# A change to a kernel

A Trainium2 kernel in raw Bass. Each change is traced through the code before it is run; then its result is given, and at the end why.

## The inputs

The reference program's inputs, by name, type and shape:

~~~text
x: float32 [16, 64, 256]
ctx_768: float32 [16, 1024, 192]
L0_xattn_Wq: float32 [256, 256]
L0_xattn_bq: float32 [256]
L0_xattn_Wk: float32 [256, 192]
L0_xattn_bk: float32 [256]
L0_xattn_Wv: float32 [256, 192]
L0_xattn_bv: float32 [256]
L0_attn_w_qkv: float32 [256, 768]
L0_attn_ln_w: float32 [256]
L0_attn_w_proj: float32 [256, 256]
L0_ffn_gate_w: float32 [8, 256]
L0_ffn_w1: float32 [8, 256, 704]
L0_ffn_w2: float32 [8, 704, 256]
L0_ffn_w3: float32 [8, 256, 704]
L0_ffn_sw1: float32 [256, 384]
L0_ffn_sw2: float32 [384, 256]
L0_ffn_sw3: float32 [256, 384]
L1_xattn_Wq: float32 [256, 256]
L1_xattn_bq: float32 [256]
L1_xattn_Wkv: float32 [512, 192]
L1_xattn_bkv: float32 [512]
L1_xattn_Wo: float32 [256, 256]
L1_xattn_bo: float32 [256]
L1_attn_attention_mask: int32 [4, 512]
L1_attn_ln_attn_g: float32 [256]
L1_attn_ln_attn_b: float32 [256]
L1_attn_Wq: float32 [256, 256]
L1_attn_bq: float32 [256]
L1_attn_Wk: float32 [256, 256]
L1_attn_bk: float32 [256]
L1_attn_Wv: float32 [256, 256]
L1_attn_bv: float32 [256]
L1_attn_ln_conv_g: float32 [256]
L1_attn_ln_conv_b: float32 [256]
L1_attn_conv_w: float32 [256, 64, 4]
L1_attn_conv_b: float32 [256]
L1_attn_ln_boom_g: float32 [256]
L1_attn_ln_boom_b: float32 [256]
L1_attn_Wb: float32 [1024, 256]
L1_attn_bb: float32 [1024]
L1_attn_Wu: float32 [256, 1024]
L1_attn_bu: float32 [256]
L1_ffn_router_W: float32 [256, 8]
L1_ffn_router_b: float32 [8]
L1_ffn_W1: float32 [8, 256, 1024]
L1_ffn_b1: float32 [8, 1024]
L1_ffn_W2: float32 [8, 1024, 256]
L1_ffn_b2: float32 [8, 256]
L2_xattn_Wq: float32 [256, 512]
L2_xattn_Wk: float32 [192, 512]
L2_xattn_Wv: float32 [192, 512]
L2_xattn_Wo: float32 [512, 256]
L2_xattn_bo: float32 [256]
L2_attn_theta_log: float32 [128]
L2_attn_nu_log: float32 [128]
L2_attn_gamma_log: float32 [128]
L2_attn_B_re: float32 [128, 256]
L2_attn_B_im: float32 [128, 256]
L2_attn_C_re: float32 [256, 128]
L2_attn_C_im: float32 [256, 128]
L2_attn_D: float32 [256]
L2_ffn_Wg: float32 [256, 8]
L2_ffn_bg: float32 [8]
L2_ffn_W1: float32 [8, 256, 1024]
L2_ffn_W2: float32 [8, 256, 1024]
L2_ffn_W3: float32 [8, 1024, 256]
L3_xattn_Wq: float32 [256, 512]
L3_xattn_Wk: float32 [192, 512]
L3_xattn_Wv: float32 [192, 512]
L3_xattn_Wo: float32 [512, 256]
L3_xattn_bo: float32 [256]
L3_attn_in_proj_w: float32 [256, 1024]
L3_attn_conv_w: float32 [512, 1, 3]
L3_attn_conv_b: float32 [512]
L3_attn_x_proj_w: float32 [512, 544]
L3_attn_dt_proj_w: float32 [512, 512]
L3_attn_dt_proj_b: float32 [512]
L3_attn_out_proj_w: float32 [512, 256]
L3_attn_A_log: float32 [512, 16]
L3_attn_D_param: float32 [512]
L3_ffn_k0: bool [512, 1024]
L3_ffn_k1: bool [1024, 1024]
L3_ffn_k2: bool [1024, 256]
L3_ffn_s0: float32 []
L3_ffn_s1: float32 []
L3_ffn_s2: float32 []
~~~

## The kernel

This version passes the check below. Parts that the changes do not touch are left out, as marked.

~~~python
import concourse.bass as bass
from concourse import mybir
from contextlib import ExitStack
F32 = mybir.dt.float32
F32R = mybir.dt.float32r
U8 = mybir.dt.uint8
I32 = mybir.dt.int32
ALU = mybir.AluOpType
ACT = mybir.ActivationFunctionType
AX = mybir.AxisListType
P = 128
B, S, D = 16, 64, 256
T = B * S
NT = T // P
DC = D // P
SK, CC = 1024, 192
C1 = CC - P
KT = SK // P
HALF = 512
HT = NT // 2
EPS = 1e-5
# ... lines 22 to 32 stand in the diff
        self.gathered = [nc.alloc_semaphore(f"rows_gathered_{n}") for n in range(len(LANDINGS))]
# ... lines 34 to 38 left out
        self.slots_gathered = [nc.alloc_semaphore(f"slots_gathered_{n}") for n in range(len(LANDINGS))]
        self.slots_gathered_early = [nc.alloc_semaphore(f"early_slots_gathered_{n}") for n in range(2)]
        self.far = nc.alloc_semaphore("weights_of_later_stages")
# ... lines 42 to 51 left out
        for to, source in loads:
# ... lines 53 to 57 left out
class Stage:
    def __init__(self, chip):
        self.chip, self.nc = chip, chip.nc
        self.mine = list(chip.sets[chip.stages % 2])
        self.other = chip.sets[(chip.stages + 1) % 2]
        self.first = chip.stages == 0
        chip.stages += 1
        self.stack = ExitStack()
# ... lines 66 to 70 left out
    def sbuf(self, *shape, dtype=F32):
        self.chip.names = n = self.chip.names + 1
        return self.stack.enter_context(self.nc.sbuf_tensor(f"buf{n}", list(shape), dtype))
    def psum(self, *shape):
        self.chip.names = n = self.chip.names + 1
        return self.stack.enter_context(self.nc.psum_tensor(f"acc{n}", list(shape), F32))
    def sems(self, n):
        return [self.mine.pop() for _ in range(n)]
# ... lines 79 to 81 left out
        return self.stack.enter_context(self.nc.Block(no_gpsimd_drain=True))
# ... lines 83 to 87 left out
class Chain:
    def __init__(self, eng, sem, base=0):
        self.eng, self.sem, self.base, self.n = eng, sem, base, 0
    def link(self, ins):
        self.n += 1
        ins.then_inc(self.sem, 1)
        self.eng.wait_ge(self.sem, self.base + self.n)
class Statistics:
    def __init__(self, chip, st, src, twice=False, ahead=False):
        self.src, self.twice, self.n, self.ahead = src, twice, chip.norm, ahead
        self.measured, self.rooted = st.sems(2)
        self.raw = st.sbuf(P, NT, 6)
    def tile(self, dve, j):
        n = self.n
        if self.ahead and j == NT - 1:
            return
        dve.bn_stats(self.raw[:, j, :], self.src[:, j, :]).then_inc(self.measured, 1)
        dve.wait_ge(self.measured, 2 * j + 1)
        dve.bn_aggr(n.mv[:, j, :], self.raw[:, j, :]).then_inc(self.measured, 1)
# ... lines 107 to 115 left out
        c.link(dve.scalar_tensor_tensor(out=n.shift[:, :], in0=n.mv[:, :, 0], scalar=-1.0, in1=n.rstd[:, :],
                                        op0=ALU.mult, op1=ALU.mult))
# ... lines 118 to 123 left out
    def root(self, act):
        n = self.n
        if self.ahead:
            act.wait_ge(self.measured, 2)
            act.activation(n.std[:, 0:1], n.mv[:, 0, 1:2], ACT.Sqrt, bias=n.eps[:, 0:1])
            return
        act.wait_ge(self.measured, 2 * NT)
        act.activation(n.std[:, :], n.mv[:, :, 1], ACT.Sqrt, bias=n.eps[:, 0:1]).then_inc(self.rooted, 1)
        if self.twice:
            act.wait_ge(self.measured, 2 * NT + 3)
            act.activation(n.std[:, :], n.var[:, :], ACT.Sqrt, bias=n.eps[:, 0:1]).then_inc(self.rooted, 1)
class Ahead:
    def __init__(self, chip, st, statistics, keep, tiles):
        self.chip, self.statistics, self.keep, self.tiles = chip, statistics, keep, tiles
        self.links = 0
        self.rooted, self.inverted, self.normed, self.turned = st.sems(4)
        chip.normed_tiles = tiles
    def normalise(self, pool, tiles):
        n, s, at = self.chip.norm, self.statistics, slice(tiles.start, tiles.stop)
        pool.wait_ge(s.measured, 2 * tiles.stop)
        c = Chain(pool, self.rooted, self.links)
        c.link(pool.tensor_scalar(n.spread[:, at], n.mv[:, at, 1], EPS, None, ALU.add))
        c.link(pool.tensor_tensor(n.rstd[:, at], n.spread[:, at], n.minus_half[:, at], ALU.pow))
        self.links += c.n
        for j in tiles:
            pool.tensor_scalar(self.keep[:, j, :], s.src[:, j, :], n.mv[:, j, 0:1], n.rstd[:, j:j + 1],
                               ALU.subtract, ALU.mult).then_inc(self.normed, 1)
    def wait_normed(self, eng):
        eng.wait_ge(self.normed, self.tiles)
    def root(self, act, j):
        n = self.chip.norm
        act.wait_ge(self.statistics.measured, 2 * j + 2)
        act.activation(n.std[:, j:j + 1], n.mv[:, j, 1:2], ACT.Sqrt, bias=n.eps[:, 0:1]).then_inc(self.rooted, 1)
# ... lines 157 to 160 left out
    def scale(self, pool):
        n, s = self.chip.norm, self.statistics
        for j in range(self.tiles):
            pool.wait_ge(self.inverted, j + 1)
            pool.tensor_scalar(self.keep[:, j, :], s.src[:, j, :], n.mv[:, j, 0:1], n.rstd[:, j:j + 1],
                               ALU.subtract, ALU.mult).then_inc(self.normed, 1)
# ... lines 167 to 172 left out
    def copy(self, act, acc, dst, gain=None):
        act.wait_ge(self.turned, 1)
        for c in range(DC):
            if gain is None:
# ... lines 177 to 182 stand in the diff
        self.spread, self.minus_half = sb(P, NT), sb(P, NT)
        self.var, self.std, self.rstd, self.shift, self.rstd2, self.shift2 = (sb(P, NT) for _ in range(6))
def idle_products(chip, pe, acc, n):
    for _ in range(n):
# ... lines 187 to 192 stand in the diff
    def wait(self, eng, h):
        if not self.first:
# ... lines 195 to 201 left out
def normed_jobs(chip, src, keep, dst, ident, jobs, loads=(), gain=None, twice=False, sets=(), setup=None, early=None,
                at=None, then=None, nbanks=4, also=None, stats=None, own=None, each_half=None, rest_at=None, ahead=None, both=False):
# ... lines 204 to 213 stand in the diff
        done = {"act": act_done, "dve": dve_done, "steps": steps, "act_steps": act_steps}
        early, then, at = early or {}, then or {}, at or {}
        statistics = Statistics(chip, st, stats, ahead=ahead is not None) if stats is not None else None
        next_norm = Ahead(chip, st, statistics, ahead, NT - 1) if ahead is not None else None
# ... lines 218 to 226 stand in the diff
                for c in range(DC):
                    ins = pe.transpose(turned[c][j // HT][:, tile(j % HT)], keep[:, j, tile(c)], ident[:, :])
# ... lines 229 to 237 left out
        for _, _, _, on, _ in jobs:
            counts[on] += 1
            turn.append(counts[on])
        if rest_at is None:
            rest_at = next((i for i, job in enumerate(jobs) if job[0]), len(jobs))
        block = st.block()
        def to(c, h):
# ... lines 245 to 253 left out
        def _(sync):
            st.clear_other_set(sync)
            chip.load_far(sync, loads)
            if also is not None:
# ... lines 258 to 266 stand in the diff
                dve.wait_ge(last_rooted, 1)
                dve.reciprocal(rstd[:, first:NT], n.std[:, first:NT]).then_inc(last_measured, 1)
                dve.wait_ge(last_measured, 3)
            for j in by_vector:
                dve.tensor_scalar(keep[:, j, :], src[:, j, :], n.mv[:, j, 0:1], rstd[:, j:j + 1],
                                  ALU.subtract, ALU.mult).then_inc(dve_normed, 1)
            for buffer, value in sets:
                dve.memset(buffer, value).then_inc(cleared, 1)
            if "dve" in early:
                early["dve"](dve)
            if first and both:
                dve.wait_ge(features_turned, HT)
                dve.tensor_copy(to(1, 1), source(1, 1)).then_inc(dve_copied, 1)
            for h in range(0 if first else 2):
                dve.wait_ge(features_turned, 4 * h + 4)
                if gain is None:
                    dve.tensor_copy(to(1, h), source(1, h)).then_inc(dve_copied, 1)
                else:
                    dve.tensor_scalar(to(1, h), source(1, h), gain[:, 0, 1:2], gain[:, 1, 1:2], ALU.mult, ALU.add
# ... lines 286 to 296 stand in the diff
                if on == "dve":
                    dve.wait_ge(filled, i + 1)
                    write(dve, banks[i % nbanks][rows(r), 0:w]).then_inc(dve_done, 1)
# ... lines 300 to 303 left out
            if statistics:
# ... lines 305 to 316 stand in the diff
                    copy_by_act(act, c, 1).then_inc(act_copied, 1)
            for h in range(0 if first else 2):
                act.wait_ge(features_turned, 4 * h + 4)
# ... lines 320 to 329 stand in the diff
                if on == "act":
                    act.wait_ge(filled, i + 1)
                    write(act, banks[i % nbanks][rows(r), 0:w]).then_inc(act_done, 1)
            if "act" in then:
                then["act"](act, done)
            if next_norm:
                next_norm.wait_normed(act)
# ... lines 337 to 372 left out
def matmul_jobs(chip, jobs, loads, setup=None, nbanks=6, then=None, stats=None, twice=False, ahead=(), also=None, first=None,
                between=None):
    nc = chip.nc
    with Stage(chip) as st:
        banks = [st.psum(P, HALF) for _ in range(nbanks)]
        loaded, prepared, filled, act_done, dve_done, steps, act_steps, pool_steps = st.sems(8)
# ... lines 379 to 381 left out
        for _, _, on, _ in jobs:
            counts[on] += 1
            turn.append(counts[on])
        statistics = Statistics(chip, st, stats, twice=twice) if stats is not None else None
# ... lines 386 to 462 left out
def halves(h):
    return slice(h * HALF, (h + 1) * HALF)
# ... lines 465 to 468 left out
    def __init__(self, chip, sb, w):
        self.chip = chip
        self.par, self.restart = sb(P, 3), sb(P, S)
        self.tmp, self.scratch = sb(P, 8), sb(P, 2, S)
        self.cos, self.sin = sb(P, S + 1), sb(P, S + 1)
        self.drive_cos, self.drive_sin, self.minus_cos, self.minus_sin = (sb(P, S) for _ in range(4))
        self.loads = [(self.par[:, n:n + 1], w["L2_attn_" + x]) for n, x in enumerate(("theta_log", "nu_log", "gamma_log"))
                      ] + [(self.restart[:, :], w["L2_attn_restart"].partition_broadcast(P))]
        self.theta, self.rate, self.gamma, self.size = (self.tmp[:, n:n + 1] for n in range(4))
        self.steps = 0
    def exponents(self, act):
        chip, par = self.chip, self.par
# ... lines 481 to 484 left out
        act.activation(self.size, self.rate, ACT.Exp, scale=-1.0).then_inc(chip.lam_ready, 1)
# ... lines 486 to 530 left out
        sb = buffers(chip, es)
# ... lines 532 to 534 left out
        back = [sb(P, T) for _ in range(4)]
# ... lines 536 to 609 left out
    views, at = [], 0
# ... lines 611 to 623 left out
    def sb(*shape, dtype=F32):
        chip.names = n = chip.names + 1
        return es.enter_context(chip.nc.sbuf_tensor(f"buf{n}", list(shape), dtype))
    return sb
def tile(j):
    return slice(j * P, (j + 1) * P)
# ... lines 630 to 632 left out
def binary_mlp(chip, X, xn, xnT, ident, w, front, ahead):
    F = 1024
# ... lines 635 to 637 left out
        sb = buffers(chip, es)
# ... lines 639 to 766 left out
def conv_pool_mlp(chip, X, xn, xnT, ident, w, front, ahead):
    K, F = 4, 1024
# ... lines 769 to 772 left out
        sb = buffers(chip, es)
# ... lines 774 to 908 left out
        normed_jobs(chip, H, xn, aT, ident, [], gain=gains[:, 1], stats=H, ahead=xn, own=pooled,
                    then={"act": lambda act, done: work["act"](act)})
        g = sb(P, FC, T)
        jobs = []
# ... lines 913 to 917 left out
        normed_jobs(chip, H, xn, aT, ident, jobs, gain=gains[:, 2], rest_at=2)
        jobs = []
# ... lines 920 to 926 left out
        matmul_jobs(chip, jobs, [], stats=X, ahead=ahead)
E = 8
def peeled(eng, n, first=1, last=0):
# ... lines 930 to 937 left out
    jobs = []
# ... lines 939 to 944 left out
    normed_jobs(chip, X, xn, xnT, ident, jobs, loads=loads, both=True, then={"dve": lambda dve, done: chip.wait_far(dve)})
class Choice:
    def __init__(self, sb, logits, K):
        self.logits, self.K = logits, K
        self.by_expert, self.all_by_expert, self.upto = sb(P, K, E, NT), sb(P, E, NT), sb(P, E, NT)
        self.picks = self.by_expert[:, :, :, :].rearrange("p k e j -> p k j e")
        self.both = self.all_by_expert[:, :, :].rearrange("p e j -> p j e")
        self.hit, self.rest, self.ex, self.place = (sb(P, NT, E) for _ in range(4))
        self.part, self.top, self.best = sb(P, K, NT, E), sb(P, NT), sb(P, NT)
# ... lines 954 to 993 left out
    def shift(self, dve):
# ... lines 995 to 998 left out
    def weigh(self, c, dve, scale, over_all):
        K = self.K
# ... lines 1001 to 1012 left out
TILES = 26
def routing_tables(sb, w, first_rows=False):
# ... lines 1015 to 1019 left out
def routed_experts(chip, X, xn, xnT, ident, logits, K, tables, width, gated, loads_of, ahead, shared=None):
    nc = chip.nc
    by_products = shared is None
    bias = not gated
# ... lines 1024 to 1027 left out
    with ExitStack() as es:
        sb = buffers(chip, es)
        choice = Choice(sb, logits, K)
        tiles, base, grid = sb(P, E), sb(P, E), sb(P, TILES * E)
        behind, lower, tile_rows, descending, ascending, restart = (tables[n] for n in (
            "behind", "lower", "tile_rows", "descending", "ascending", "restart"))
        ones, tile_expert, half = sb(P, P), sb(P, TILES), sb(1, 2)
        expert_int, rounds_int = sb(1, TILES, dtype=I32), sb(1, 2, dtype=I32)
        row, scale = sb(P, K, NT), sb(P, K, NT)
        row_int = sb(P, K, NT, dtype=I32)
        def place(c, dve, pos, count):
            g = grid[:, 0:E * E].rearrange("p (a b) -> p a b", b=E)
            square = [P, E, E]
            c.link(dve.tensor_tensor(g, count.unsqueeze(2).broadcast_to(square),
                                     tile_rows[:, 0:E].unsqueeze(1).broadcast_to(square), ALU.is_gt))
            c.link(dve.tensor_reduce(tiles[:, :], g, AX.X, ALU.add))
# ... lines 1044 to 1061 left out
        with Stage(chip) as st:
# ... lines 1063 to 1065 left out
            rows_in = [st.sbuf(P, D) for _ in range(2)]
# ... lines 1067 to 1073 stand in the diff
            acc_down = [st.psum(P, D) for _ in range(2)]
            acc_turn = st.psum(P, DC, P)
            acc_route = st.psum(P, HALF)
            acc_pos, acc_count = acc_route[:, 0:NT * E], acc_route[:, NT * E:NT * E + E]
            up_in, down_in, row_in, written = st.sems(2), st.sems(2), st.sems(2), st.sems(2)
            steps, ranked, numbered, placed, tabled, shifted, exp_done = st.sems(7)
            scattered, gathered = chip.scattered, chip.gathered
            sent, layer = chip.moved * NT * 16, chip.routed
            chip.moved += K
            chip.routed += 1
            (padded, turned, taken_ready, up_filled, silu_done, hid_ready, down_filled, given_ready,
             rest_filled, rest_done, first_added, added, earlier_written, all_written) = st.sems(14)
            n_up, n_down = (UP, 2 if last < P else 1) if gated else (UP, 2)
            if shared:
# ... lines 1088 to 1094 stand in the diff
            def rounds_of(eng):
# ... lines 1096 to 1100 left out
            def wait_past(eng, sem, value):
# ... lines 1102 to 1151 left out
            def _(pool):
                pool.wait_ge(chip.rows_cleared, 32)
                pool.wait_ge(placed, 1)
                for j in range(NT):
                    for k in range(K):
                        pool.indirect_dma_start(chip.sent_rows, bass.IndirectOffsetOnAxis(row_int[:, k, j:j + 1], axis=0),
                                                xn[:, j, :], None).then_inc(scattered, 16)
# ... lines 1159 to 1170 stand in the diff
            def _(pe):
# ... lines 1172 to 1235 left out
                for i in rounds(pe, count):
                    for x in range(2):
# ... lines 1238 to 1241 left out
                            take(1, 0, 1)
# ... lines 1243 to 1250 stand in the diff
                    act.wait_ge(turned, n + 1)
                    wait_past(act, up_filled, (n - 1) * M)
                    act.copy(taken[x][:, :, :], acc_turn[:, :, :]).then_inc(taken_ready, 1)
# ... lines 1254 to 1265 left out
                for i in rounds(act, count):
                    for x in range(2):
# ... lines 1268 to 1281 left out
                        if gated:
                            act.wait_ge(down_filled, n + 1)
                            wait_past(act, written[x], i * 16)
                            act.copy(given[x][:, :], acc_down[x][:, :]).then_inc(given_ready, 1)
                        act.wait_ge(given_ready, n + 1)
                        act.dma_start(chip.done[bass.ds(n, 1)].rearrange("o p d -> (o p) d"), given[x][:, :]
                                      ).then_inc(written[x], 16)
# ... lines 1289 to 1295 stand in the diff
# ... lines 1296 to 1322 left out
                if shared:
                    for n in range(3, 4 * MS, 2):
                        combine(n)
                    for j in range(NT):
                        dve.wait_ge(rest_filled, 4 * MS + j + 1)
                        dve.tensor_tensor(X[:, j, :], X[:, j, :], acc_up[j % RING][:, 0:D], ALU.add
                                          ).then_inc(rest_done, 1)
# ... lines 1330 to 1335 stand in the diff
                for i in rounds(dve, count):
                    for x in range(2):
# ... lines 1338 to 1344 left out
                        else:
# ... lines 1346 to 1348 left out
                            dve.tensor_tensor(given[x][:, :], acc_down[x][:, :], b_dn[x][:, :], ALU.add
                                              ).then_inc(given_ready, 1)
                if K == 2:
# ... lines 1352 to 1369 stand in the diff
# ... lines 1370 to 1375 left out
        sb = buffers(chip, es)
# ... lines 1377 to 1395 left out
        sb = buffers(chip, es)
# ... lines 1397 to 1409 left out
class FirstExperts:
    HID = 1024
    def __init__(self, chip, sb, w):
        self.chip, self.w = chip, w
        self.W1, self.W2 = ([sb(P, DC, self.HID) for _ in range(2)] for _ in range(2))
        self.W3 = [sb(P, self.HID // P, D) for _ in range(2)]
# ... lines 1416 to 1420 left out
def capacity_experts(chip, X, xn, xnT, ident, w, front, ahead):
# ... lines 1422 to 1427 left out
    K = 2
    RING = 4
    with ExitStack() as es:
        sb = buffers(chip, es)
        gate, gb = front
        logits = sb(P, NT, E)
        choice = Choice(sb, logits, K)
        spill = sb(P, NT, E)
        behind, ones, firsts = sb(P, P), sb(P, P), sb(P, 3 * E)
        descending, restart = sb(P, E), sb(P, E * NT)
        row, scale = sb(P, K, NT), sb(P, K, NT)
        to_int, from_int = sb(P, K, NT, dtype=I32), sb(P, K, NT, dtype=I32)
        first_rows = sb(P, 2, CAP)
        gate_products(chip, X, xn, xnT, ident, gate, gb, logits,
                      [(behind[:, :], w["behind"]), (firsts[:, :], w["firsts"].partition_broadcast(P)),
# ... lines 1443 to 1458 left out
        with Stage(chip) as st:
# ... lines 1460 to 1462 left out
# ... lines 1463 to 1469 stand in the diff
            acc_turn = st.psum(P, DC, HALF // 2)
            acc_back = st.psum(HC, 2, D)
            acc_pos = st.psum(P, HALF)[:, 0:NT * E]
            up_in, down_in, row_in, written, written_early = (st.sems(2) for _ in range(5))
# ... lines 1474 to 1480 stand in the diff
# ... lines 1481 to 1505 left out
            def _(pool):
                pool.wait_ge(chip.slots_cleared, 48)
                pool.wait_ge(placed, 1)
                for j in range(NT):
# ... lines 1510 to 1512 left out
                    if j % 2:
                        pool.wait_ge(scattered, 16 * K * (j + 1))
                pool.wait_ge(found, 1)
                for k in (1, 0):
                    for x in range(2):
                        if k:
                            pool.wait_ge(written_early[x], (E - x) // 2 * 16)
# ... lines 1520 to 1526 stand in the diff
            def _(pe):
# ... lines 1528 to 1558 left out
                for e in range(E):
# ... lines 1560 to 1584 left out
                    for c in range(DC):
                        for k in range(M):
                            if c == 0:
                                pe.wait_ge(hid_ready, e * M + k + 1)
                            ins = pe.matmul(acc_down[:, c, 0:CAP], W3[x][:, k, tile(c)], hid[:, k, :],
# ... lines 1590 to 1597 stand in the diff
                    act.wait_ge(turned, e + 1)
                    if e >= 2:
                        act.wait_ge(up_filled, (e - 1) * M)
                    act.copy(taken[e % 2][:, :, :], acc_turn[:, :, 0:CAP]).then_inc(taken_ready, 1)
# ... lines 1602 to 1609 left out
                for e in range(E):
                    for m in range(M):
# ... lines 1612 to 1615 left out
                        act.activation(sil[:, n % RING, :], acc_up[n % RING][:, 0, 0:CAP], ACT.Silu).then_inc(silu_done, 1)
# ... lines 1617 to 1621 left out
                    if e:
# ... lines 1623 to 1629 stand in the diff
                    dve.wait_ge(turned_back, e + 1)
                    if e >= 2:
# ... lines 1632 to 1651 stand in the diff
                choice.count_up(dve, restart[:, :]).then_inc(ranked, 1)
# ... lines 1653 to 1655 left out
                dve.tensor_copy(to_int[:, :, :], row[:, :, :]).then_inc(placed, 1)
# ... lines 1657 to 1668 left out
                dve.wait_ge(has_row_ready, 2 * NT)
# ... lines 1670 to 1675 stand in the diff
                    for m in range(M):
                        n = e * M + m
                        dve.wait_ge(silu_done, n + 1)
                        dve.tensor_tensor(hid[:, m, :], sil[:, n % RING, :], acc_up[n % RING][:, 1, 0:CAP], ALU.mult
                                          ).then_inc(hid_ready, 1)
# ... lines 1681 to 1689 stand in the diff
def one_head_xattn(chip, X, xn, xnT, ident, w, front, ahead):
    nc = chip.nc
    PAIRS, RING = NT, 4
    Wq, bq = front
    with ExitStack() as es:
        sb = buffers(chip, es)
# ... lines 1696 to 1720 left out
        jobs = []
# ... lines 1722 to 1726 left out
        normed_jobs(chip, X, xn, xnT, ident, jobs, also=load_pairs(1), loads=chip.phases.loads,
                    then={"dve": lambda dve, done: chip.wait_far(dve)})
        jobs = []
# ... lines 1730 to 1736 left out
        matmul_jobs(chip, jobs, [], first=chip.phases.exponents,
                    then={"pool": lambda pool, done: chip.phases.angle(pool)}, also=load_pairs(2))
# ... lines 1739 to 1872 left out
                def scale(p):
                    v = slice(p, p + 1)
                    dve.reciprocal(inverse[:, v], total[:, v]).then_inc(inverse_ready, 1)
                    dve.wait_ge(inverse_ready, p + 1)
                    dve.wait_ge(mixed_filled, p + 1)
                    if p:
                        dve.wait_ge(mixed_turned, p)
                    dve.tensor_scalar(mixed[:, :], acc_o, inverse[:, v], None, ALU.mult).then_inc(mixed_ready, 1)
                def add(p):
                    dve.wait_ge(y_filled, p + 1)
                    dve.tensor_tensor(X[:, p, :], X[:, p, :], acc_y[:, 0:D], ALU.add).then_inc(added, 1)
                    dve.wait_ge(added, p + 1)
                    statistics.tile(dve, p)
# ... lines 1886 to 1902 left out
        statistics = Statistics(chip, st, X)
# ... lines 1904 to 1936 left out
def attend_eight(chip, X, xn, xnT, q0, q1, Wv0, Wv1, Wo, bias, first, w, ident, ahead):
    nc = chip.nc
    HEADS = 8
    PAIRS = B * 2
# ... lines 1941 to 1960 left out
        statistics = Statistics(chip, st, X, ahead=True)
        next_norm = Ahead(chip, st, statistics, xn, NT - 1)
# ... lines 1963 to 2176 left out
            def add(g):
                if g == 0:
                    dve.wait_ge(biased, 1)
                dve.wait_ge(y_filled, g + 1)
                dve.tensor_tensor(X[:, g, :], X[:, g, :], acc_y, ALU.add).then_inc(added, 1)
                dve.wait_ge(added, g + 1)
                statistics.tile(dve, g)
# ... lines 2184 to 2199 left out
def eight_head_xattn(chip, X, xn, xnT, ident, w, Wq, ahead):
    HEADS, DH = 8, 64
    INNER = HEADS * DH
    MC = INNER // P
    with ExitStack() as es:
        sb = buffers(chip, es)
        q0, q1 = sb(P, B, HEADS, S), sb(P, B, HEADS, S)
        Wv0, Wv1, Wo, bias = sb(P, MC, P), sb(P, MC, P), sb(P, MC, D), sb(P, D)
# ... lines 2208 to 2256 left out
    HT = KT // 2
    with ExitStack() as es:
        sb = buffers(chip, es)
# ... lines 2260 to 2262 left out
        Wo, bias, bk, bv = sb(P, DC, D), sb(P, D), sb(P, DC), sb(P, DC)
        own, shift = sb(P, 2 * DH), sb(P, DC, 2)
# ... lines 2265 to 2273 left out
        jobs = []
# ... lines 2275 to 2537 left out
                def add(g):
                    if g == 0:
                        dve.wait_ge(biased, 1)
                    dve.wait_ge(y_filled, g + 1)
                    dve.tensor_tensor(X[:, g, :], X[:, g, :], acc_y, ALU.add).then_inc(added, 1)
                    dve.wait_ge(added, g + 1)
                    statistics.tile(dve, g)
# ... lines 2545 to 2570 left out
        sb = buffers(chip, es)
# ... lines 2572 to 2899 left out
        jobs = []
# ... lines 2901 to 2910 left out
        matmul_jobs(chip, jobs, [], stats=X, ahead=ahead,
                    between={1 + n: first_signs(n % DC, n // DC) for n in range(4)})
# ... lines 2913 to 2915 left out
def local_attention(chip, X, xn, xnT, ident, w, W, ahead):
    nc = chip.nc
    DH = 16
    GROUPS = NT
    with ExitStack() as es:
        sb = buffers(chip, es)
# ... lines 2922 to 2924 left out
        late = []
        with ExitStack() as inner:
# ... lines 2927 to 2963 left out
            def root(act, done):
                act.wait_ge(done["steps"], 4 * NT + 2)
                act.activation(std[:, :], ms[:, :], ACT.Sqrt).then_inc(done["act_steps"], 1)
# ... lines 2967 to 2975 left out
            for c in range(DC):
                chip.names += 1
                late.append(es.enter_context(nc.psum_tensor(f"acc{chip.names}", [P, HALF], F32)))
# ... lines 2979 to 3019 left out
        with Stage(chip) as st:
# ... lines 3021 to 3151 left out
            def _(dve):
# ... lines 3153 to 3162 left out
                def normalise(g):
                    t, n = blocks(probs[g % 3]), total[g % 2]
                    dve.wait_ge(exp_done, g + 1)
                    dve.tensor_reduce(n[:, :], t, AX.X, ALU.add).then_inc(summed, 1)
                    dve.wait_ge(summed, g + 1)
                    dve.reciprocal(n[:, :], n[:, :]).then_inc(inverted, 1)
                    dve.wait_ge(inverted, g + 1)
                    dve.tensor_tensor(t, t, n[:, :].unsqueeze(2).broadcast_to([P, 16, S]), ALU.mult).then_inc(normed, 1)
                def add(g):
                    dve.wait_ge(y_filled, g + 1)
                    dve.tensor_tensor(X[:, g, :], X[:, g, :], acc_y[:, 0:D], ALU.add).then_inc(added, 1)
                    dve.wait_ge(added, g + 1)
                    statistics.tile(dve, g)
# ... lines 3176 to 3183 left out
def program(nc, w, out, stages):
    chip = Chip(nc)
    with ExitStack() as es:
        X = es.enter_context(nc.sbuf_tensor("x_tokens", [P, NT, D], F32))
        xn = es.enter_context(nc.sbuf_tensor("xn_tokens", [P, NT, D], F32))
        xnT = es.enter_context(nc.sbuf_tensor("xn_features", [P, DC, T], F32))
        ident = es.enter_context(nc.sbuf_tensor("identity", [P, P], F32))
        zeros = chip.zeros = es.enter_context(nc.sbuf_tensor("zeros", [P, D], F32))
        chip.sent_rows = nc.dram_tensor("rows_sent", [TILES * P, D], F32, kind="Internal").ap()
        chip.done_rows = nc.dram_tensor("rows_done", [TILES * P, D], F32, kind="Internal").ap()
        slots = E * int(T / E * 1.25)
        chip.slots_sent = nc.dram_tensor("slots_sent", [slots + E * T, D], F32, kind="Internal").ap()
        chip.slots_done = nc.dram_tensor("slots_done", [slots + 1, D], F32, kind="Internal").ap()
# ... lines 3197 to 3202 stand in the diff
            own = {k[len(prefix):]: v for k, v in w.items() if k.startswith(prefix)}
            return {**own, "ctx": w["ctx"], "ctxT": w["ctxT"], "x": w["x"], "identity": w["identity"]}
        fronts = [FRONTS[s](chip, sub(s + "_")) for s in stages] + [((), [])]
        chip.first_loads = fronts[0][1]
        chip.ident = ident
        chip.out = out
# ... lines 3209 to 3356 left out
~~~

## The check

Each version is built for the chip and then run in the instruction-level simulator with its race detector on. The run must end, and the outputs must be finite and agree with the reference within bounds. A version can fail by a data race, a semaphore race, a deadlock, NaN or inf, wrong values, a read of memory that it has not written, or a refusal by the build. The simulator fills memory that was never written with NaN and refuses most reads of bytes that still belong to an earlier tile. The race detector takes semaphore waits and drains, with what follows from them, as order. Queue order serves between TensorE's matmuls and transposes, except in the row-tile case below; on another engine it does not order a compute instruction's write after an earlier compute instruction's read, whatever the distance. It also counts as data races, when nothing orders them, two engines on one PSUM bank and 32-partition quadrant, reads included; two matmuls from different row tiles of one tiling mode into one bank and quadrant; and two Pool instructions in which different Q7 cores both read or both write the same 16 partitions, the cores being counted from each operand's start partition. A wait on an engine's compute instruction covers its earlier compute instructions. Most reads of SBUF or PSUM bytes last written under another tensor's name are refused, padding included.

## Change 1, to the kernel above

~~~diff
--- before.py
+++ after.py
@@ -22,11 +22,12 @@
 LANDINGS = ((0, 1), (2, 3), (4, 5), (6,), (7,))
 LANDING = [n for n, tiles in enumerate(LANDINGS) for _ in tiles]
 class Chip:
-    SEMS = 32
+    SEMS = 36
     def __init__(self, nc):
         self.nc = nc
         self.sets = [[nc.alloc_semaphore(f"stage_{s}_{n}") for n in range(self.SEMS)] for s in range(2)]
         self.stages = self.names = self.normed_tiles = 0
+        self.late = None
         self.folded = nc.alloc_semaphore("residual_folded")
         self.rows_cleared = nc.alloc_semaphore("rows_cleared")
         self.scattered = nc.alloc_semaphore("rows_scattered")
@@ -177,6 +178,86 @@
                 act.copy(dst[:, c, halves(0)], acc(c))
             else:
                 act.activation(dst[:, c, halves(0)], acc(c), ACT.Identity, bias=gain[:, 1, c:c + 1], scale=gain[:, 0, c:c + 1])
+class FirstHalf:
+    def __init__(self, chip, st, statistics, keep, dst, banks):
+        self.chip, self.statistics, self.keep, self.dst, self.banks = chip, statistics, keep, dst, banks
+        self.scaled, self.by_act, self.by_dve, self.turned = st.sems(4)
+        chip.normed_tiles = HT
+    def scale(self, dve, x):
+        n, at = self.chip.norm, slice(2 * x, 2 * x + 2)
+        dve.wait_ge(self.statistics.rooted, x + 1)
+        c = Chain(dve, self.scaled, 2 * x)
+        c.link(dve.reciprocal(n.rstd[:, at], n.std[:, at]))
+        c.link(dve.scalar_tensor_tensor(out=n.shift[:, at], in0=n.mv[:, at, 0], scalar=-1.0, in1=n.rstd[:, at],
+                                        op0=ALU.mult, op1=ALU.mult))
+    def on_vector(self, dve, measure):
+        n, src = self.chip.norm, self.statistics.src
+        for j in range(HT - 1):
+            measure(j)
+        self.scale(dve, 0)
+        measure(HT - 1)
+        self.scale(dve, 1)
+        dve.tensor_scalar(self.keep[:, 2, :], src[:, 2, :], n.mv[:, 2, 0:1], n.rstd[:, 2:3], ALU.subtract, ALU.mult
+                          ).then_inc(self.by_dve, 1)
+        dve.wait_ge(self.turned, 1)
+        dve.tensor_copy(self.dst[:, 1, halves(0)], self.banks[1])
+    def on_scalar(self, act):
+        n, src = self.chip.norm, self.statistics.src
+        def root(x):
+            at = slice(2 * x, 2 * x + 2)
+            act.wait_ge(self.statistics.measured, 4 * x + 4)
+            act.activation(n.std[:, at], n.mv[:, at, 1], ACT.Sqrt, bias=n.eps[:, 0:1]).then_inc(self.statistics.rooted, 1)
+        def normalise(j):
+            act.activation(self.keep[:, j, :], src[:, j, :], ACT.Identity, bias=n.shift[:, j:j + 1], scale=n.rstd[:, j:j + 1]
+                           ).then_inc(self.by_act, 1)
+        root(0)
+        act.wait_ge(self.scaled, 2)
+        normalise(0)
+        normalise(1)
+        root(1)
+        act.wait_ge(self.scaled, 4)
+        normalise(3)
+        act.wait_ge(self.turned, 1)
+        act.copy(self.dst[:, 0, halves(0)], self.banks[0])
+    def on_tensor(self, pe):
+        for j, sem, value in ((0, self.by_act, 1), (1, self.by_act, 2), (2, self.by_dve, 1), (3, self.by_act, 3)):
+            pe.wait_ge(sem, value)
+            for c in range(DC):
+                ins = pe.transpose(self.banks[c][:, tile(j)], self.keep[:, j, tile(c)], self.chip.ident[:, :])
+        ins.then_inc(self.turned, 1)
+class LateRows:
+    def __init__(self, chip, landed):
+        self.chip, self.landed = chip, landed
+    def measure(self, dve, c, X, j):
+        chip, n = self.chip, self.chip.norm
+        dve.wait_ge(*self.landed(j))
+        c.link(dve.scalar_tensor_tensor(out=X[:, j, :], in0=chip.late_rows[:, j - HT, :], scalar=chip.late_scale[:, j - HT:j - HT + 1],
+                                        in1=X[:, j, :], op0=ALU.mult, op1=ALU.add))
+        c.link(dve.bn_stats(n.raw[:, :], X[:, j, :]))
+        c.link(dve.bn_aggr(n.mv[:, j, :], n.raw[:, :]))
+    def scale(self, dve, c, at):
+        n = self.chip.norm
+        c.link(dve.reciprocal(n.rstd[:, at], n.std[:, at]))
+        c.link(dve.scalar_tensor_tensor(out=n.shift[:, at], in0=n.mv[:, at, 0], scalar=-1.0, in1=n.rstd[:, at],
+                                        op0=ALU.mult, op1=ALU.mult))
+    def on_vector(self, dve, X, measured, rooted):
+        c = Chain(dve, measured)
+        for j in range(HT, NT - 1):
+            self.measure(dve, c, X, j)
+        dve.wait_ge(rooted, 1)
+        self.scale(dve, c, slice(HT, HT + 2))
+        self.measure(dve, c, X, NT - 1)
+        dve.wait_ge(rooted, 2)
+        self.scale(dve, c, slice(HT + 2, NT))
+    def on_scalar(self, act, measured, rooted, normalise):
+        n = self.chip.norm
+        for x, roots_at, scaled_at, tiles in ((0, 6, 11, (4, 5)), (1, 14, 16, (7,))):
+            at = slice(HT + 2 * x, HT + 2 * x + 2)
+            act.wait_ge(measured, roots_at)
+            act.activation(n.std[:, at], n.mv[:, at, 1], ACT.Sqrt, bias=n.eps[:, 0:1]).then_inc(rooted, 1)
+            act.wait_ge(measured, scaled_at)
+            for j in tiles:
+                normalise(j)
 class Norm:
     def __init__(self, sb):
         self.mv, self.eps, self.raw = sb(P, NT, 2), sb(P, 1), sb(P, 6)
@@ -187,6 +268,8 @@
         pe.matmul(acc[:, 0:D], chip.ident[:, :], chip.zeros[:, :], start=True, stop=True)
 BY_SCALAR = (1, 4, 6)
 BY_VECTOR = (0, 2, 3, 5, 7)
+LATE_BY_SCALAR = (4, 5, 7)
+LATE_BY_VECTOR = (6,)
 class Features:
     def __init__(self, first, both, dve_copied, act_copied):
         self.first, self.both, self.dve_copied, self.act_copied = first, both, dve_copied, act_copied
@@ -204,10 +287,15 @@
     nc = chip.nc
     n = chip.norm
     first, chip.normed_tiles = chip.normed_tiles, 0
+    late, chip.late = chip.late, None
     rstd, shift = (n.rstd2, n.shift2) if twice else (n.rstd, n.shift)
-    by_scalar, by_vector = ((), tuple(range(first, NT))) if first else (BY_SCALAR, BY_VECTOR)
+    by_scalar, by_vector = BY_SCALAR, BY_VECTOR
+    if late:
+        by_scalar, by_vector, both, nbanks = LATE_BY_SCALAR, LATE_BY_VECTOR, True, nbanks + DC
+    elif first:
+        by_scalar, by_vector = (), tuple(range(first, NT))
     with Stage(chip) as st:
-        turned = [[st.psum(P, HALF) for h in range(2)] for c in range(DC)]
+        turned = [[None if late and h == 0 else st.psum(P, HALF) for h in range(2)] for c in range(DC)]
         banks = [st.psum(P, HALF) for _ in range(nbanks)]
         (cleared, dve_normed, act_normed, features_turned, dve_copied, act_copied, prepared, filled, act_done, dve_done,
          steps, act_steps, last_measured, last_rooted) = st.sems(14)
@@ -218,9 +306,7 @@
         features = Features(first, both, dve_copied, act_copied)
         def turn_tiles(pe, tiles):
             for j in tiles:
-                if first and j >= first:
-                    pe.wait_ge(dve_normed, j - first + 1)
-                elif j in by_scalar:
+                if j in by_scalar:
                     pe.wait_ge(act_normed, by_scalar.index(j) + 1)
                 elif j in by_vector:
                     pe.wait_ge(dve_normed, by_vector.index(j) + 1)
@@ -258,9 +344,18 @@
                 also(sync)
             if "sync" in work:
                 work["sync"](sync)
+        def prepare(dve):
+            chain = Chain(dve, steps)
+            setup(dve, chain)
+            chain.link(dve.engine_nop())
+            dve.sem_inc(prepared, 1)
         @block.vector
         def _(dve):
-            if first:
+            if late:
+                if setup is not None:
+                    prepare(dve)
+                late.on_vector(dve, src, last_measured, last_rooted)
+            elif first:
                 dve.bn_stats(n.raw[:, :], src[:, NT - 1, :]).then_inc(last_measured, 1)
                 dve.wait_ge(last_measured, 1)
                 dve.bn_aggr(n.mv[:, NT - 1, :], n.raw[:, :]).then_inc(last_measured, 1)
@@ -286,11 +381,8 @@
                                       ).then_inc(dve_copied, 1)
                 if each_half is not None:
                     each_half(dve, h, turned, dve_copied, act_copied)
-            if setup is not None:
-                chain = Chain(dve, steps)
-                setup(dve, chain)
-                chain.link(dve.engine_nop())
-                dve.sem_inc(prepared, 1)
+            if setup is not None and not late:
+                prepare(dve)
             for i, (half, pairs, (r, w), on, write) in enumerate(jobs):
                 if i in at.get("dve", {}):
                     at["dve"][i](dve, done)
@@ -305,12 +397,17 @@
                 statistics.close(dve)
         @block.scalar
         def _(act):
-            if first:
-                act.wait_ge(last_measured, 2)
-                act.activation(n.std[:, first:NT], n.mv[:, first:NT, 1], ACT.Sqrt, bias=n.eps[:, 0:1]).then_inc(last_rooted, 1)
-            for j in by_scalar:
+            def normalise(j):
                 act.activation(keep[:, j, :], src[:, j, :], ACT.Identity, bias=shift[:, j:j + 1], scale=rstd[:, j:j + 1]
                                ).then_inc(act_normed, 1)
+            if late:
+                late.on_scalar(act, last_measured, last_rooted, normalise)
+            else:
+                if first:
+                    act.wait_ge(last_measured, 2)
+                    act.activation(n.std[:, first:NT], n.mv[:, first:NT, 1], ACT.Sqrt, bias=n.eps[:, 0:1]).then_inc(last_rooted, 1)
+                for j in by_scalar:
+                    normalise(j)
             def last_half():
                 act.wait_ge(features_turned, HT)
                 for c in range(1 if both else DC):
@@ -320,10 +417,10 @@
                 copy_by_act(act, 0, h).then_inc(act_copied, 1)
             if "act" in early:
                 early["act"](act)
-            if first and not jobs:
+            if first and not jobs or late:
                 last_half()
             for i, (half, pairs, (r, w), on, write) in enumerate(jobs):
-                if first and i == rest_at:
+                if first and not late and i == rest_at:
                     last_half()
                 if i in at.get("act", {}):
                     at["act"][i](act, done)
@@ -1067,7 +1164,7 @@
             taken = [st.sbuf(P, DC, P) for _ in range(2)]
             sil, hid = st.sbuf(P, RING, P), st.sbuf(P, M, P)
             given = [st.sbuf(P, D) for _ in range(2)]
-            back = st.sbuf(P, NT, K, D)
+            back, back_early = st.sbuf(P, HT, D), st.sbuf(P, NT, D) if K == 2 else None
             if by_products:
                 has_row, has_row_ready = st.sbuf(P, NT, P), st.sem()
             acc_up = [st.psum(P, HALF) for _ in range(RING)]
@@ -1088,7 +1185,11 @@
                 s1, s3, s2, hid_s = shared
                 MS = s2.shape[1]
                 gate_s = st.sbuf(P, RING, HALF)
-            statistics = Statistics(chip, st, X)
+            statistics = Statistics(chip, st, X, ahead=True)
+            next_norm = FirstHalf(chip, st, statistics, xn, xnT, [a[:, :] for a in acc_up[0:DC]])
+            def landed(j):
+                return gathered[LANDING[j]], 16 * len(LANDINGS[LANDING[j]]) * (layer + 1)
+            chip.late = LateRows(chip, landed)
             block = st.block()
             def up(x, u, m):
                 return acc_up[(x * M + m) % RING][:, u * P:(u + 1) * P]
@@ -1159,12 +1260,13 @@
                 if K == 2:
                     pool.wait_ge(earlier_written, 2)
                     for j in range(NT):
-                        pool.indirect_dma_start(back[:, j, 1, :], None, chip.done_rows,
+                        pool.indirect_dma_start(back_early[:, j, :], None, chip.done_rows,
                                                 bass.IndirectOffsetOnAxis(row_int[:, 1, j:j + 1], axis=0)
                                                 ).then_inc(chip.gathered_early[j // 4], 16)
                 pool.wait_ge(all_written, 1)
                 for j in range(NT):
-                    pool.indirect_dma_start(back[:, j, 0, :], None, chip.done_rows,
+                    to = back[:, j, :] if j < HT else chip.late_rows[:, j - HT, :]
+                    pool.indirect_dma_start(to, None, chip.done_rows,
                                             bass.IndirectOffsetOnAxis(row_int[:, 0, j:j + 1], axis=0)
                                             ).then_inc(gathered[LANDING[j]], 16)
             @block.tensor
@@ -1243,8 +1345,9 @@
                         else:
                             take(n + 1, i + x, 1 - x)
                             down_products(n, i, x)
-                pe.wait_ge(added, NT - 2)
-                idle_products(chip, pe, acc_down[0], 6)
+                pe.wait_ge(added, 2)
+                idle_products(chip, pe, acc_down[0], 5)
+                next_norm.on_tensor(pe)
             @block.scalar
             def _(act):
                 def take_out(n, x):
@@ -1289,7 +1392,7 @@
                 for x in range(2):
                     act.wait_ge(written[x], count * 16)
                 act.sem_inc(all_written, 1)
-                statistics.root(act)
+                next_norm.on_scalar(act)
             @block.vector
             def _(dve):
                 def combine(n):
@@ -1330,6 +1433,7 @@
                     dve.wait_ge(rest_done, 2 * MS + NT)
                 dve.wait_ge(exp_done, 1)
                 choice.weigh(c, dve, scale, True)
+                c.link(dve.tensor_copy(chip.late_scale[:, :], scale[:, 0, HT:NT]))
                 dve.wait_ge(tabled, 1)
                 silu_before = 2 * MS if shared else 0
                 count = rounds_of(dve)
@@ -1352,18 +1456,16 @@
                     for j in range(NT):
                         if j % 4 == 0:
                             dve.wait_ge(chip.gathered_early[j // 4], 64)
-                        dve.scalar_tensor_tensor(out=X[:, j, :], in0=back[:, j, 1, :], scalar=scale[:, 1, j:j + 1],
+                        dve.scalar_tensor_tensor(out=X[:, j, :], in0=back_early[:, j, :], scalar=scale[:, 1, j:j + 1],
                                                  in1=X[:, j, :], op0=ALU.mult, op1=ALU.add).then_inc(first_added, 1)
                     dve.wait_ge(first_added, NT)
-                for j in range(NT):
-                    g = LANDING[j]
-                    if j == LANDINGS[g][0]:
-                        dve.wait_ge(gathered[g], 16 * len(LANDINGS[g]) * (layer + 1))
-                    dve.scalar_tensor_tensor(out=X[:, j, :], in0=back[:, j, 0, :], scalar=scale[:, 0, j:j + 1],
+                def measure(j):
+                    dve.wait_ge(*landed(j))
+                    dve.scalar_tensor_tensor(out=X[:, j, :], in0=back[:, j, :], scalar=scale[:, 0, j:j + 1],
                                              in1=X[:, j, :], op0=ALU.mult, op1=ALU.add).then_inc(added, 1)
                     dve.wait_ge(added, j + 1)
                     statistics.tile(dve, j)
-                statistics.close(dve)
+                next_norm.on_vector(dve, measure)
 SHARED = 384
 def shared_and_routed_front(chip, w):
     gate, s1, s3, s2 = front_views(chip, (DC, E), (DC, SHARED), (DC, SHARED), (SHARED // P, D))
@@ -1463,7 +1565,7 @@
             sil, hid = st.sbuf(P, RING, CAP), st.sbuf(P, M, CAP)
             out = st.sbuf(P, DC, CAP)
             given = [st.sbuf(HC, 2, D) for _ in range(2)]
-            back = st.sbuf(P, NT, K, D)
+            back, back_early = st.sbuf(P, HT, D), st.sbuf(P, NT, D)
             has_row, has_row_ready = [st.sbuf(P, NT, CAP) for _ in range(2)], st.sem()
             acc_up = [st.psum(P, 2, HALF // 2) for _ in range(RING)]
             acc_down = st.psum(P, DC, HALF // 2)
@@ -1474,7 +1576,11 @@
             scattered, gathered = chip.slots_scattered, chip.slots_gathered
             (turned, taken_ready, up_filled, silu_done, hid_ready, down_filled, out_ready, turned_back, given_ready,
              added, steps, ranked, numbered, placed, found, shifted, exp_done) = st.sems(17)
-            statistics = Statistics(chip, st, X)
+            statistics = Statistics(chip, st, X, ahead=True)
+            next_norm = FirstHalf(chip, st, statistics, xn, xnT, [a.rearrange("p u r -> p (u r)") for a in acc_up[0:DC]])
+            def landed(j):
+                return gathered[LANDING[j]], 16 * len(LANDINGS[LANDING[j]])
+            chip.late = LateRows(chip, landed)
             sent = chip.slots_sent[0:SLOTS].rearrange("(e s p) d -> e p s d", s=2, p=HC)
             done = chip.slots_done[0:SLOTS].rearrange("(e s p) d -> e p s d", s=2, p=HC)
             early = chip.slots_early[0:SLOTS - CAP].rearrange("(e s p) d -> e p s d", s=2, p=HC)
@@ -1520,7 +1626,8 @@
                         else:
                             pool.wait_ge(written[x], E // 2 * 16)
                     for j in range(NT):
-                        pool.indirect_dma_start(back[:, j, k, :], None, (chip.slots_done, chip.slots_early)[k],
+                        to = back_early[:, j, :] if k else back[:, j, :] if j < HT else chip.late_rows[:, j - HT, :]
+                        pool.indirect_dma_start(to, None, (chip.slots_done, chip.slots_early)[k],
                                                 bass.IndirectOffsetOnAxis(from_int[:, k, j:j + 1], axis=0)
                                                 ).then_inc(chip.slots_gathered_early[j // 4] if k else gathered[LANDING[j]], 16)
             @block.tensor
@@ -1590,8 +1697,9 @@
                                             start=(k == 0), stop=(k == M - 1))
                     ins.then_inc(down_filled, 1)
                 give(E - 1)
-                pe.wait_ge(added, 2 * NT - 4)
-                idle_products(chip, pe, acc_up[0][:, 0, :], 7)
+                pe.wait_ge(added, NT + 2)
+                idle_products(chip, pe, acc_up[DC][:, 0, :], 5)
+                next_norm.on_tensor(pe)
             @block.scalar
             def _(act):
                 def take_out(e):
@@ -1623,7 +1731,7 @@
                         act.wait_ge(turned_back, e)
                     act.copy(out[:, :, :], acc_down[:, :, 0:CAP]).then_inc(out_ready, 1)
                 put_out(E - 1)
-                statistics.root(act)
+                next_norm.on_scalar(act)
             @block.vector
             def _(dve):
                 def give_out(e):
@@ -1632,20 +1740,19 @@
                         dve.wait_ge(written[e % 2], e // 2 * 16)
                         dve.wait_ge(written_early[e % 2], e // 2 * 16)
                     dve.tensor_copy(given[e % 2][:, :, :], acc_back[:, :, :]).then_inc(given_ready, 1)
-                def add(k):
+                def add_early():
                     for j in range(NT):
-                        g = LANDING[j]
-                        if k and j % 4 == 0:
+                        if j % 4 == 0:
                             dve.wait_ge(chip.slots_gathered_early[j // 4], 64)
-                        if k == 0 and j == LANDINGS[g][0]:
-                            dve.wait_ge(gathered[g], 16 * len(LANDINGS[g]))
-                        if k == 0:
-                            dve.wait_ge(added, j + 1)
-                        dve.scalar_tensor_tensor(out=X[:, j, :], in0=back[:, j, k, :], scalar=scale[:, k, j:j + 1],
+                        dve.scalar_tensor_tensor(out=X[:, j, :], in0=back_early[:, j, :], scalar=scale[:, 1, j:j + 1],
                                                  in1=X[:, j, :], op0=ALU.mult, op1=ALU.add).then_inc(added, 1)
-                        if k == 0:
-                            dve.wait_ge(added, NT + j + 1)
-                            statistics.tile(dve, j)
+                def measure(j):
+                    dve.wait_ge(*landed(j))
+                    dve.wait_ge(added, NT + j)
+                    dve.scalar_tensor_tensor(out=X[:, j, :], in0=back[:, j, :], scalar=scale[:, 0, j:j + 1],
+                                             in1=X[:, j, :], op0=ALU.mult, op1=ALU.add).then_inc(added, 1)
+                    dve.wait_ge(added, NT + j + 1)
+                    statistics.tile(dve, j)
                 c = Chain(dve, steps)
                 c.link(dve.memset(ones[:, :], 1.0))
                 choice.choose(c, dve, descending[:, :])
@@ -1670,6 +1777,7 @@
                 find(c, dve).then_inc(found, 1)
                 dve.wait_ge(exp_done, 1)
                 choice.weigh(c, dve, scale, False)
+                c.link(dve.tensor_copy(chip.late_scale[:, :], scale[:, 0, HT:NT]))
                 for e in range(E):
                     if e:
                         dve.wait_ge(down_filled, e)
@@ -1681,9 +1789,8 @@
                         if e and m == 2:
                             give_out(e - 1)
                 give_out(E - 1)
-                for k in (1, 0):
-                    add(k)
-                statistics.close(dve)
+                add_early()
+                next_norm.on_vector(dve, measure)
 def one_head_xattn_front(chip, w):
     Wq, bq = front_views(chip, (DC, D), (DC,))
     return (Wq, bq), [(Wq[:, :, :], w["Wq"]), (bq, w["bq"])]
@@ -3197,6 +3304,8 @@
         chip.slots_early = nc.dram_tensor("slots_early", [slots - slots // E + 1, D], F32, kind="Internal").ap()
         chip.sent, chip.done = (r.rearrange("(n p) d -> n p d", p=P) for r in (chip.sent_rows, chip.done_rows))
         chip.norm = Norm(buffers(chip, es))
+        chip.late_rows = es.enter_context(nc.sbuf_tensor("late_rows", [P, HT, D], F32))
+        chip.late_scale = es.enter_context(nc.sbuf_tensor("late_scale", [P, HT], F32))
         chip.phases = Phases(chip, buffers(chip, es), w)
         chip.front = es.enter_context(nc.sbuf_tensor("first_weights", [P, FRONT], F32))
         def sub(prefix):
~~~

### Trace

1. The hunks in order.
 - `SEMS` goes 32→36; `chip.late` is new.
 - `FirstHalf` (in-stage norm, transpose and copy of tiles 0–3) and `LateRows` (tiles 4–7 in the following stage) are new.
 - `LATE_BY_SCALAR`/`LATE_BY_VECTOR` are new.
 - `normed_jobs`: takes `chip.late`, sets `both`, `nbanks + DC`, `turned[c][0] = None`, moves `setup` ahead, and calls `last_half` before the jobs.
 - `turn_tiles` drops its `first` branch.
 - `routed_experts`: `back` split into `back`, `back_early`, `chip.late_rows`; new pe, act and dve tails; `late_scale` copy.
 - `capacity_experts`: the same, with `add_early`.
 - `program`: `late_rows` and `late_scale` allocated.

2. Semaphore supply. Routed: 8 (`up_in`…`written`) + 7 + 14 + 1 (`has_row_ready`) = 30, `Statistics` 2, `FirstHalf` 4, giving 36, exactly `SEMS`. The old total was 32 = old `SEMS`, so no left-out request exists on that path. Capacity: 10 + 17 + 1 + 2 + 4 = 34. The two sets grow by 8 in all. This closes.

3. Space. Old `back` was 8·K·1024 B: 16 KiB at K=2, 8 KiB at K=1. New: 4 + 8 KiB, or 4 KiB alone, plus the global 4 KiB and 16 B. The expert stages gain about nothing; other stages gain about 4 KiB. The totals are not printed. PSUM in the late stage: `turned` has 2 banks, `banks` 4+2 = 6, total 8, equal to the former 4+4.

4. `FirstHalf` by hand. dve: `measure(0)`, `(1)`, `(2)` bring `measured` to 6. Act `root(0)` waits 4·0+4 = 4, writes `std[:, 0:2]`, `rooted`=1. dve `scale(0)` waits `rooted` 1 and chains `scaled` to 1, 2. Act waits 2 and normalises 0 and 1 (`by_act`=2). dve `measure(3)` brings `measured` to 8. Act `root(1)` waits 8, `rooted`=2. dve `scale(1)`, with base 2, reaches 4. Act normalises 3 (`by_act`=3); dve normalises 2. No wait points backwards. Does `mv[:, 2, 0:1]` have an ordered writer? Act waited for `measured` 8 before `rooted` 2, on which dve waits, so yes.

5. PE tail. It waits `added` 2 (routed) or NT+2 = 10 (capacity: `add_early` gives 8, then two measures). Idle products go to `acc_down[0]` or `acc_up[2]`; D=256 columns fit in both. Transposes wait `by_act` 1, 2, `by_dve` 1, `by_act` 3, matching tiles 0, 1, 2, 3. They write `acc_up[0]` and `acc_up[1]`, one 2 KiB bank each. Could act or dve still read those banks? The added rows depend on stored expert outputs, which depend on the earlier `acc_up` reads. After `turned`, act copies bank 0 and dve bank 1, with no later PE write. The two readers are in different banks, so the PSUM collision rule in the Trainium skill's PSUM page is met.

6. `xn` and `xnT` reuse. Scatters read `xn`; gathers of results come after those rows were used, and dve/act write `xn` only after `landed`. The `xnT` copies follow `turned`, which PE issues after its own earlier `xnT` reads. Closed as far as printed.

7. Capacity banks use `a.rearrange("p u r -> p (u r)")` on a tensor object: 2·256 = 512 adjacent columns, matching `tile(j)` up to 512 and `halves(0)`. Layout is legal.

8. Gathers. K=1 uses `back[:, j, :]` for j<4 and `late_rows[:, j - 4, :]` otherwise; sizes match. Semaphore targets are unchanged: landing 2 counts 32 per layer, landings 3 and 4 count 16. `landed(4)` returns `gathered[2], 32 * (layer + 1)`, the full count. The Trainium skill's DMA page says only the full amount means that all data has landed, and the wait asks for both DMAs of the landing. The semaphores belong to `chip`, not to the cleared stage sets, so a landing after the stage ends is not lost.

9. The scale. `c.link(dve.tensor_copy(chip.late_scale[:, :], scale[:, 0, HT:NT]))` waits for itself. Its source is `weigh`'s output; `weigh`'s last lines are left out, though it receives the chain `c`. Shapes [P,4] agree. The `late_scale` and `late_rows` names persist past the stage, so the later reads are not stale-name reads.

10. `LateRows` by hand. Chain: tile 4 → 3, tile 5 → 6, tile 6 → 9; `rooted` 1; scale → 11; tile 7 → 14; `rooted` 2; scale → 16. Act waits 6, roots 4:6, waits 11, normalises 4, 5; waits 14, roots 6:8, waits 16, normalises 7. dve then normalises 6. `n.raw` is shared, but every link is waited for. All constants agree.

11. `turn_tiles`. Tiles 4, 5, 7 wait `act_normed` 1, 2, 3; tile 6 waits `dve_normed` 1. For the old `first=7` case `by_vector` is (7,), index 0, wait 1: same as the removed branch.

12. Could `turned[c][0] = None` be used? The printed first-half copies run `range(0 if first else 2)`, with `first`=4 giving none, and `last_half` uses half 1. Lines 229 to 237 and 245 to 253 are left out, so a use there cannot be seen.

13. Could `last_half` before the jobs stop PE? Act and dve wait `features_turned` HT before evacuating any job. PE runs jobs before `rest_at`, so at most 6 may be filled before the transposes. With 2, 4 or 6 first-half jobs the six banks suffice; this appears to be what `nbanks + DC` pays for. With more, a cycle would arise. The job lists of the stages after the expert layers are left out, as is the stage order.

14. `prepare` earlier. `setup` runs on its own `steps` chain; the `prepared` count is unchanged. It uses a separate semaphore from `last_measured`, so the counts do not mix.

15. Gathers now outlive the stage while `row_int` / `from_int` is released. Could the next stage overwrite the indices before Pool has used them? Act outputs and dve jobs come after `measured` 16 and all `landed` waits, so they are ordered. Sync loads and `setup` are not behind those waits. Their addresses and the block's exit ordering (`no_gpsimd_drain=True`) are not printed. The suspicion stays open; no printed line shows an overlap.

16. Other readers of X: the following `normed_jobs` completes each of tiles 4–7 before it normalises that tile. Whether an expert stage could be last, or be followed by something other than `normed_jobs`, depends on left-out lines.

17. Weighing. All visible counts, shapes and banks agree. The remaining risks are possible only: indices released under late gathers, more than six early jobs, and an unseen use of `turned[c][0]`. The riskiest new access is the cross-stage read of `late_rows`, closed by `dve.wait_ge(*self.landed(j))` with full chip-level counts. A pass is forecast; a data race on released bytes is the likeliest failure.

Verdict before the run: it passes the check (chance of passing: 64 in 100).

### Result

The version failed with a data race.

~~~text
RaceCondition: Single-core race (core 0)
WRITE(buf204) without proper synchronization with prior op READ(buf171) that updates rows_gathered_2 to 16, but this WRITE only waited on rows_gathered_2 >= 0. The current op is SDMA packets on HWDGE queue of SP (qSPDynamicHW) engines 0,1,2,3,4,5,6,7,8,9,10,11,12,13,14,15 (#197 on engine 0).
Prior Instruction I-2854 :  PL DMACopy out=[dt.float32@late_rows_set:[[1024, 128], [1, 256]]] in=[dt.float32@rows_done_set:[[256, 3328], [1, 256]], dt.int32@buf171_set+4:[[16, 128], [1, 1]], R[Pool_last_index_2852]] queue=qPoolDynamic mode=Copy oob_is_err=True cce_op=AluOpType.bypass single_packet=False ant_dge_precooked=False  update:S[rows_gathered_2]+=16
Current Instruction I-3733 :  SP DMACopy out=[dt.float32@buf204_set:[[256, 128], [1, 256]]] in=[dt.float32@in_L1_xattn_Wv_set:[[256, 128], [1, 256]]] queue=qSPDynamicHW mode=Copy oob_is_err=True cce_op=AluOpType.bypass single_packet=False ant_dge_precooked=True  update:S[weights_of_later_stages]+=16
~~~

## Trying a fix

Step 15 found it: `buf171` is `row_int`, row step 16 = K·NT at K=2, offset 4 = tile 4, read into `late_rows`. SP's `buf204` load waited on `rows_gathered_2` >= 0. Indices must outlive the stage, whoever writes next; `from_int` has the same slip.

~~~diff
--- before.py
+++ after.py
@@ -1132,5 +1132,5 @@
         expert_int, rounds_int = sb(1, TILES, dtype=I32), sb(1, 2, dtype=I32)
         row, scale = sb(P, K, NT), sb(P, K, NT)
-        row_int = sb(P, K, NT, dtype=I32)
+        row_int = chip.row_index[K]
         def place(c, dve, pos, count):
             g = grid[:, 0:E * E].rearrange("p (a b) -> p a b", b=E)
@@ -1539,5 +1539,5 @@
         descending, restart = sb(P, E), sb(P, E * NT)
         row, scale = sb(P, K, NT), sb(P, K, NT)
-        to_int, from_int = sb(P, K, NT, dtype=I32), sb(P, K, NT, dtype=I32)
+        to_int, from_int = sb(P, K, NT, dtype=I32), chip.slot_index
         first_rows = sb(P, 2, CAP)
         gate_products(chip, X, xn, xnT, ident, gate, gb, logits,
@@ -3307,4 +3307,7 @@
         chip.late_rows = es.enter_context(nc.sbuf_tensor("late_rows", [P, HT, D], F32))
         chip.late_scale = es.enter_context(nc.sbuf_tensor("late_scale", [P, HT], F32))
+        lasting = buffers(chip, es)
+        chip.row_index = {k: lasting(P, k, NT, dtype=I32) for k in (1, 2)}
+        chip.slot_index = lasting(P, 2, NT, dtype=I32)
         chip.phases = Phases(chip, buffers(chip, es), w)
         chip.front = es.enter_context(nc.sbuf_tensor("first_weights", [P, FRONT], F32))
~~~

The index buffers live as long as `late_rows`, so no later tensor takes their bytes while a gather reads them. If a later expert layer rewrote them, it would do so on the vector engine, which has by then waited for every landing. The lasting cost is 64 + 32 + 64 = 160 bytes per partition. Space totals are not printed, K is taken to be 1 or 2, and a hidden fault in the late stage remains possible. Chance of passing: 77 in 100.

The patched version passed the check.

The run confirms that indices which outlive the layer, on whose `es` the old ones were allocated, remove the race; the patched version was not run on a chip. The patch cures the fault and adds no wait: the late gathers still overlap the next stage. It gives up only 160 bytes per partition. `from_int` was mended too, which no run tested alone. That the vector engine writes `row_int` rests on left-out lines.

## Why change 1 failed

The deciding rule is from the DMA page of the Trainium skill: a DMA is known to be complete once its full completion increment has arrived, and being issued earlier does not order it before a DMA on another queue. The gather runs on Pool's queue and the load on SP's, and nothing that SP waited for followed from the gather's completion. Before the change, dve waited for every `gathered[g]` inside the stage, so all gathers had landed before the stage ended, and the next owner of the bytes wrote them only afterwards. The order between blocks rests on left-out lines, but the version before the change passed the check.

Whether a chip is harmed is unclear, since the point at which Pool reads the indices is not given here; an early overwrite would gather wrong rows.

The trace in hindsight. Step 15 asked the right question: "Could the next stage overwrite the indices before Pool has used them?" It found that sync loads are not behind the landing waits, then left the point open because addresses were not printed. Step 17 treated it as merely possible and forecast a pass. It also called the cross-stage read of `late_rows` the riskiest new access, while the unguarded one was the gather's read of its indices.

The printed code was enough to lean the other way: `sb` allocates on the layer's `es`, the next stage's sync block runs `chip.load_far(sync, loads)`, and there `landed` is waited for only by dve. Step 9 even noted that `late_scale` and `late_rows` outlive the stage, without putting the same question to the gather's index operand. Step 6 considered reuse of `xn` and `xnT` but not of the indices.

The other doubts of step 17, more than six early jobs and a use of `turned[c][0]`, concern code that the patched version keeps, and neither failed there. The semaphore, bank and chain counts of steps 2, 3, 4, 10 and 11 hold.

To carry over. When a change moves the wait for a DMA past the end of the scope that holds its operands, check the lifetime of every operand, an index buffer included, against every later write to its bytes that is not ordered after that DMA.
